# Routed experts regrouped from 128-row half-tiles to whole 256-row tiles, with tile counts, PSUM bank parity, store counts and weight-offset registers reworked to match

A Trainium2 kernel in raw Bass, reviewed for correctness before it was run.

## The reference

~~~python
import numpy as np
import jax
import jax.numpy as jnp
def _softmax(x, axis=-1):
    return jax.nn.softmax(x, axis=axis)
def _gelu(x):
    return jax.nn.gelu(x, approximate=True)
def _silu(x):
    return jax.nn.silu(x)
def _sigmoid(x):
    return jax.nn.sigmoid(x)
def _layernorm(x, axis=-1, eps=1e-05):
    m = jnp.mean(x, axis=axis, keepdims=True)
    v = jnp.var(x, axis=axis, keepdims=True)
    return (x - m) / jnp.sqrt(v + eps)
def _scatter_add(tgt, idx, src, axis=0):
    return tgt.at[idx].add(src)
def _segment_sum(src, seg, n):
    return jax.ops.segment_sum(src, seg, n)
kernel_name = 'mk_macaron_d1_jaxref_r8_ac37a9'
def setup_inputs(seed: int=0):
    np.random.seed(seed)
    _w = jnp.asarray
    def _L0_attn_setup():
        import jax, jax.numpy as jnp
        import numpy as np
        D_MODEL = 128
        NUM_HEADS = 16
        D_K = D_MODEL // NUM_HEADS
        BATCH, SEQ = (2, 256)
        key = jax.random.key(seed)
        k = jax.random.split(key, 5)
        std = np.sqrt(2.0 / (D_MODEL + D_MODEL)).astype(np.float32)
        return {'x': jax.random.normal(k[0], (BATCH, SEQ, D_MODEL), dtype=jnp.float32), 'WQ': jax.random.normal(k[1], (D_MODEL, D_MODEL), dtype=jnp.float32) * std, 'WK': jax.random.normal(k[2], (D_MODEL, D_MODEL), dtype=jnp.float32) * std, 'WV': jax.random.normal(k[3], (D_MODEL, D_MODEL), dtype=jnp.float32) * std, 'WO': jax.random.normal(k[4], (D_MODEL, D_MODEL), dtype=jnp.float32) * std}
    _L0_attn_in = _L0_attn_setup()
    def _L0_ffn_setup():
        import jax, jax.numpy as jnp
        import numpy as np
        B, T, D, H, E, TOPK = (2, 256, 128, 256, 8, 2)
        key = jax.random.key(seed)
        ks = jax.random.split(key, 5)
        s_in = 1.0 / np.sqrt(D)
        s_hid = 1.0 / np.sqrt(H)
        return {'x': jax.random.normal(ks[0], (B, T, D), dtype=jnp.float32), 'gate_w': jax.random.normal(ks[1], (E, D), dtype=jnp.float32) * s_in, 'w1': jax.random.normal(ks[2], (E, H, D), dtype=jnp.float32) * s_in, 'w2': jax.random.normal(ks[3], (E, D, H), dtype=jnp.float32) * s_hid, 'w3': jax.random.normal(ks[4], (E, H, D), dtype=jnp.float32) * s_in}
    _L0_ffn_in = _L0_ffn_setup()
    _d = {'L0_attn_x': _L0_attn_in['x'], 'L0_attn_WQ': _L0_attn_in['WQ'], 'L0_attn_WK': _L0_attn_in['WK'], 'L0_attn_WV': _L0_attn_in['WV'], 'L0_attn_WO': _L0_attn_in['WO'], 'L0_ffn_gate_w': _L0_ffn_in['gate_w'], 'L0_ffn_w1': _L0_ffn_in['w1'], 'L0_ffn_w2': _L0_ffn_in['w2'], 'L0_ffn_w3': _L0_ffn_in['w3']}
    _x0 = _d['L0_attn_x']
    _d['L0_attn_x'] = jax.random.normal(jax.random.fold_in(jax.random.key(seed), 1), (16, 256, 128), dtype=_x0.dtype)
    del _x0
    return _d
def reference(L0_attn_x, L0_attn_WQ, L0_attn_WK, L0_attn_WV, L0_attn_WO, L0_ffn_gate_w, L0_ffn_w1, L0_ffn_w2, L0_ffn_w3):
    def _L0_attn_ref(x, WQ, WK, WV, WO):
        import jax, jax.numpy as jnp
        import numpy as np
        D_MODEL = 128
        NUM_HEADS = 16
        D_K = D_MODEL // NUM_HEADS
        BATCH, SEQ = (2, 256)
        B, S, E = x.shape
        mask = jnp.where(jnp.triu(jnp.ones((S, S), dtype=bool), k=1), -jnp.inf, 0.0).astype(x.dtype)
        def heads(W):
            return (x @ W).reshape(B, S, NUM_HEADS, D_K).transpose(0, 2, 1, 3)
        Q, K, V = (heads(WQ), heads(WK), heads(WV))
        score = jnp.einsum('bhqd,bhkd->bhqk', Q, K) / jnp.sqrt(jnp.asarray(D_K, x.dtype))
        score = score + mask
        score = score - jnp.max(score, axis=-1, keepdims=True)
        score = jnp.exp(score)
        score = score / jnp.sum(score, axis=-1, keepdims=True)
        out = jnp.einsum('bhqk,bhkd->bhqd', score, V)
        out = out.transpose(0, 2, 1, 3).reshape(B, S, E)
        return out @ WO
    def _L0_ffn_ref(x, gate_w, w1, w2, w3):
        import jax, jax.numpy as jnp
        import numpy as np
        B, T, D, H, E, TOPK = (2, 256, 128, 256, 8, 2)
        b, t, d = x.shape
        flat = x.reshape(-1, d)
        probs = jax.nn.softmax(flat @ gate_w.T, axis=-1)
        weights, idx = jax.lax.top_k(probs, TOPK)
        weights = weights / jnp.sum(weights, axis=-1, keepdims=True)
        combine = jnp.sum(jax.nn.one_hot(idx, E, dtype=flat.dtype) * weights[..., None], axis=1)
        h1 = jnp.einsum('nd,ehd->neh', flat, w1)
        h3 = jnp.einsum('nd,ehd->neh', flat, w3)
        y = jnp.einsum('neh,edh->ned', jax.nn.silu(h1) * h3, w2)
        out = jnp.einsum('ned,ne->nd', y, combine)
        return out.reshape(b, t, d)
    x = L0_attn_x
    x = x + 0.5 * _L0_ffn_ref(_layernorm(x, axis=-1), L0_ffn_gate_w, L0_ffn_w1, L0_ffn_w2, L0_ffn_w3)
    x = x + _L0_attn_ref(_layernorm(x, axis=-1), L0_attn_WQ, L0_attn_WK, L0_attn_WV, L0_attn_WO)
    x = x + 0.5 * _L0_ffn_ref(_layernorm(x, axis=-1), L0_ffn_gate_w, L0_ffn_w1, L0_ffn_w2, L0_ffn_w3)
    return x
_drawn_inputs = setup_inputs
def setup_inputs(seed=0):
    import zlib
    import numpy as np
    out = dict(_drawn_inputs(seed))
    spreads = {}
    factors = {}
    for name, (base, spread) in spreads.items():
        noise = np.random.default_rng([zlib.crc32(name.encode()), seed]).standard_normal(out[name].shape)
        drawn = base * np.exp(spread * noise) if base else spread * noise
        out[name] = jnp.asarray(drawn.astype(out[name].dtype))
    for name, factor in factors.items():
        out[name] = (out[name] * factor).astype(out[name].dtype)
    return out
~~~

## The kernel before

This version passed the check below.

Parts that the change does not touch are left out, as marked.

~~~python
from contextlib import ExitStack
import numpy as np
import concourse.bass as bass
from concourse import mybir
F32 = mybir.dt.float32
F16 = mybir.dt.float16
BF16 = mybir.dt.bfloat16
I32 = mybir.dt.int32
ALU = mybir.AluOpType
ACT = mybir.ActivationFunctionType
AX = mybir.AxisListType
P = 128
D = 128
SEQ = 256
HEADS, DK = 16, 8
E, HID = 8, 256
TILES = 4
GTOK = TILES * P
CHUNKS = E * HID // P
LAG = 3
HG = 4
PAIRS = 8
HALF = 64
WSCALE = 256.0
EPS = 1e-5
NEG = -1.0e30
MLIMIT = 60000.0
SM_SCALE = DK ** -0.5
SLOTS = 256
SUB = SLOTS // 2
GROUPS = 8
ALL = GROUPS * TILES
R0 = (8, 0)
RT = (24, 20)
D0 = (0, 20, 24)
DT = (8, 4, 8)
BLOCKS = tuple(n // 2 for n in DT)
NSUB = tuple((2 * n * P + E * (SUB - 1)) // SUB for n in RT)
NT = tuple(-(-n // 2) for n in NSUB)
NTMAX = max(NT)
RTMAX = max(RT)
ESUBS = RTMAX * P // SUB
U_DENSE = (0, E * BLOCKS[0] + NT[0], E * (BLOCKS[0] + BLOCKS[1]) + sum(NT))
U_TILE = tuple(U_DENSE[s] + E * BLOCKS[s] for s in range(2))
T_DENSE = (0, BLOCKS[0], BLOCKS[0] + BLOCKS[1])
Y_TILE = (0, NT[0])
Y_DENSE = (0, E * BLOCKS[0], E * (BLOCKS[0] + BLOCKS[1]))
C0 = (0, 0, DT[1])
assert not any(n % 4 for n in U_DENSE + U_TILE + Y_TILE)
D_H = 2
D_HID = 4
D_Y = 2
D_IO = 4
D_YG = 4
D_XT = 6
COLUMNS = 40
D_S = 1
D_ST = 1
D_PT = 4
D_O = 1
def freed(n):
    return n + 1
def done(n, depth=0):
    return n + 1 + depth
def build_macaron(nc, x_in, w_up1, w_up3, w_down, w_small, out, batches):
    groups = batches * SEQ // GTOK
    assert groups == GROUPS and batches == 2 * GROUPS
    rows = [n * SLOTS for n in NT]
    sorted_x = [nc.dram_tensor(f"sorted_x{k}", (rows[k], 2 * D), F16, kind="Internal").ap() for k in range(2)]
    qk_rows = [nc.dram_tensor(f"qk_rows{k}", (P, 4, GTOK), F16, kind="Internal").ap() for k in range(2)]
    sorted_y = [nc.dram_tensor(f"sorted_y{k}", (rows[k], D), F32, kind="Internal").ap() for k in range(2)]
    ctx = ExitStack()
    with ctx:
        def sb(name, shape, dt):
            return ctx.enter_context(nc.sbuf_tensor(name, shape, dt))
        def sem(name):
            return ctx.enter_context(nc.semaphore(name))
        X = sb("X", [P, groups * TILES * D], F32)
        w1h = sb("w1h", [P, E * HID], F16)
        w1l = sb("w1l", [P, E * HID], F16)
        w3h = sb("w3h", [P, E * HID], F16)
        w3l = sb("w3l", [P, E * HID], F16)
        w2h = sb("w2h", [P, CHUNKS * D], F16)
        w2l = sb("w2l", [P, CHUNKS * D], F16)
        NSMALL = 4 * D + E
# ... lines 86 to 91 left out
        causal = sb("causal", [P, 4, P], BF16)
        causal_t = sb("causal_t", [P, 4, P], BF16)
        rank = sb("rank", [P, ALL, E], F32)
        earlier = sb("earlier", [P, P], BF16)
        ones_b = sb("ones_b", [P, P], BF16)
        zeros = sb("zeros", [P, 2 * D], F16)
        bounds = sb("bounds", [P, E, ESUBS], F32)
        before = sb("before", [P, E, E], F32)
        sub_no = sb("sub_no", [P, 2 * NTMAX, E - 1], F32)
        stats = sb("stats", [P, TILES, 6], F32)
        meanvar = sb("meanvar", [P, TILES, 2], F32)
        var_eps = sb("var_eps", [P, TILES], F32)
        minus_half = sb("minus_half", [P, TILES], F32)
        rstd = sb("rstd", [P, TILES], F32)
        xn = sb("xn", [P, TILES, D], F32)
# ... lines 107 to 118 left out
        score = sb("score", [P, ALL, E], F32)
        hot1 = sb("hot1", [P, ALL, E], F32)
        hot2 = sb("hot2", [P, ALL, E], F32)
        comb = sb("comb", [P, DT[1] + DT[2], E], F32)
        top = sb("top", [P, 6, ALL], F32)
        chosen = sb("chosen", [P, RTMAX + 1, E], BF16)
        over = sb("over", [P, E, ESUBS], F32)
        nsubs = sb("nsubs", [P, E], F32)
        shares = sb("shares", [P, E, E], F32)
        start = sb("start", [P, E], F32)
        passed = sb("passed", [P, 2 * NTMAX, E - 1], F32)
        expert = sb("expert", [P, 2 * NTMAX], F32)
        woffset = sb("woffset", [P, 2, 2 * NTMAX], I32)
        place = sb("place", [P, RTMAX, E], F32)
        rowf = sb("rowf", [P, 2, RTMAX], F32)
        row = sb("row", [P, 2, 2, RTMAX], I32)
        weight = sb("weight", [P, 2, 2, ALL], F32)
        yg = sb("yg", [P, D_YG, 2, D], F32)
        qksplit = sb("qksplit", [P, 2, 4, GTOK], F16)
        zc = sb("zc", [P, 2, 2, PAIRS, GTOK], F16)
        yb = sb("yb", [P, D_IO, 2, D], F32)
        vaug = sb("vaug", [P, 2, TILES, HEADS, 32], F32)
        negmax = sb("negmax", [P, 2, PAIRS, 2, 3], F32)
# ... lines 142 to 153 left out
        def part_of(n, shape, dt=F16):
# ... lines 155 to 160 left out
            if len(shape) == 1:
                return cols.rearrange("p (n a) -> p n a", n=n)
            return cols.rearrange("p (n a b) -> p n a b", n=n, a=shape[0])
        silu = part_of(D_H, [2 * SLOTS], F32)
        prod = part_of(D_H, [2 * SLOTS], F32)
        hidh = part_of(D_HID, [2 * SLOTS])
        hidl = part_of(D_HID, [2 * SLOTS])
        xd = part_of(2, [2, SLOTS])
        xt = part_of(D_XT, [2, SLOTS])
        bank = ctx.enter_context(nc.psum_tensor("bank", [P, 8, 512], F32))
        B_H1, B_H3, B_T = 0, 2, 5
        B_Y = 4, 7
        B_S, B_ST, B_O = 0, 2, 5
        B_M0, B_M1 = 6, 7
        t_bank = bank[:, B_T, 0:SLOTS].bitcast(F16)
        def y_half(n):
            return bank[:, B_Y[n % 2], 0:2 * D]
        def rt_bank(g):
            return bank[:, B_H1 + g % 2, :].bitcast(F16)
        def rg_bank(g):
            return bank[:, B_H3 + g % 2, 0:TILES * E]
        x_loaded = [sem(f"x_loaded{g}") for g in range(GROUPS)]
        small_loaded = sem("small_loaded")
# ... lines 184 to 262 left out
        CONSTS = 23
        block = ctx.enter_context(nc.Block())
        M0_ATT = 1
        FIRST = 10
        ROUTED = FIRST + 2
        GATED = RT[1] // TILES
        assert batches == FIRST + 6
        def m0_route(g):
            if isinstance(g, int) and g >= GATED:
# ... lines 272 to 274 left out
        def m0_use(g, which=0):
            if isinstance(g, int) and (g < 2 or g == 2 and which < 3):
                return M0_ATT + 4 * g + which
            if isinstance(g, int) and g == groups - 1 and which == 3:
                return M0_ATT + 42
            return M0_ATT + 6 * g - 6 + which + (2 if which == 3 else 0)
        def y_place(s, i):
            k = Y_TILE[s] + i
            return k % D_IO, k // D_IO
        def x_place(s, i):
            k = Y_TILE[s] + i
            return k % D_XT, k // D_XT
        def block_par(p, m):
            return (T_DENSE[p] + m) % 2
        def block_end(k):
            p = max(p for p in range(3) if T_DENSE[p] <= k)
            return U_DENSE[p] + E * (k - T_DENSE[p]) + E - 1
        def tile_unit(k):
            s = 1 if k >= Y_TILE[1] else 0
            return U_TILE[s] + k - Y_TILE[s]
        def add_units(i, q):
            return [(8 * i + 2 * q + 4 + v, (2 * q + v) % D_YG, 2 * i + (2 * q + 4 + v) // D_YG) for v in (0, 1)]
# ... lines 297 to 300 left out
        AHEAD = 4
# ... lines 302 to 317 left out
        def _(sp):
# ... lines 319 to 325 left out
            def fill(k):
                sp.dma_start(sorted_x[k].rearrange("(t p) d -> p t d", p=P),
                             zeros[:, :].unsqueeze(1).broadcast_to([P, rows[k] // P, 2 * D])).then_inc(zeroed[k], 16)
            for m in range(4):
                for n, w in enumerate((w_up1, w_up3, w_down)):
# ... lines 331 to 333 left out
            fill(0)
            def load(s, i):
                x, uses = x_place(s, i)
                k = Y_TILE[s] + i
# ... lines 338 to 341 left out
            def store(s, i):
                y, _ = y_place(s, i)
                sp.wait_ge(y_copied, done(Y_TILE[s] + i, D_Y))
                sp.dma_start(sorted_y[s][i * SLOTS:(i + 1) * SLOTS, :].rearrange("(u p) d -> p u d", p=P), yb[:, y])\
                    .then_inc(y_stored[y], 16)
            def keep_products(g, par):
                hold(sp, m0_freed, m0_use(g, 2) + 1)
# ... lines 349 to 379 left out
            def experts(s):
                sp.wait_ge(scattered[s], 16 * 2 * RT[s])
                for i in range(D_XT):
                    load(s, i)
# ... lines 384 to 413 left out
            def routed_finished(g):
                sp.wait_ge(x_sum, 2 * (RT[0] + TILES * (g + 1)))
                finished(TILES * g, TILES)
            for m in range(BLOCKS[1]):
# ... lines 418 to 426 left out
            dense_finished(2, 3)
            sp.wait_ge(out_done, 16 * (RT[1] // TILES + BLOCKS[1] + BLOCKS[2]))
        @block.gpsimd
        def _(pool):
# ... lines 431 to 433 left out
            ps.memset(ident[:, :], 0.0).then_inc(consts, 1)
            pool.wait_ge(consts, 3)
            ps.affine_select(out=ident[:, :], in_=ident[:, :], compare_op=ALU.not_equal, fill=1.0, base=0,
                             pattern=[[-1, P]], channel_multiplier=1).then_inc(consts, 1)
            pool.wait_ge(consts, 4)
            ps.tensor_copy(ident_h[:, :], ident[:, :]).then_inc(consts, 1)
            ps.tensor_copy(ident_b[:, :], ident[:, :]).then_inc(consts, 1)
            def routing_constants():
                ps.iota(rank[:, :, :], pattern=[[0, ALL], [-1, E]], base=E, channel_multiplier=0,
                        allow_small_or_imprecise_dtypes=True).then_inc(consts, 1)
                ps.memset(ones_b[:, :], 1.0).then_inc(consts, 1)
                ps.memset(earlier[:, :], 1.0).then_inc(consts, 1)
                ps.memset(chosen[:, RTMAX, :], 0.0).then_inc(consts, 1)
                ps.memset(before[:, :, :], 1.0).then_inc(consts, 1)
                ps.iota(bounds[:, :, :], pattern=[[0, E], [SUB, ESUBS]], base=0, channel_multiplier=0,
                        allow_small_or_imprecise_dtypes=True).then_inc(consts, 1)
                ps.iota(sub_no[:, :, :], pattern=[[1, 2 * NTMAX], [0, E - 1]], base=0, channel_multiplier=0,
                        allow_small_or_imprecise_dtypes=True).then_inc(consts, 1)
                ps.memset(causal[:, :, :], 0.0).then_inc(consts, 1)
                ps.memset(causal_t[:, :, :], 0.0).then_inc(consts, 1)
                pool.wait_ge(consts, 15)
                ps.affine_select(out=earlier[:, :], in_=earlier[:, :], compare_op=ALU.is_ge, fill=0.0,
                                 base=-1, pattern=[[1, P]], channel_multiplier=-1).then_inc(consts, 1)
                ps.affine_select(out=before[:, :, :], in_=before[:, :, :], compare_op=ALU.is_ge, fill=0.0,
                                 base=-1, pattern=[[1, E], [-1, E]], channel_multiplier=0).then_inc(consts, 1)
                ps.affine_select(out=causal[:, :, :], in_=causal[:, :, :], compare_op=ALU.is_ge, fill=NEG,
                                 base=0, pattern=[[0, 4], [-1, P]], channel_multiplier=1).then_inc(consts, 1)
                ps.affine_select(out=causal_t[:, :, :], in_=causal_t[:, :, :], compare_op=ALU.is_ge, fill=NEG,
                                 base=0, pattern=[[0, 4], [1, P]], channel_multiplier=-1).then_inc(consts, 1)
            def attention_constants():
                pool.wait_ge(w_lo, 13)
                for par in range(2):
                    ps.memset(zc[:, par, 0].rearrange("p a b -> p (a b)").bitcast(F32), 0.0)\
                        .then_inc(consts, 1)
                    ps.memset(zc[:, par, 1], 1.0).then_inc(consts, 1)
                ps.memset(vaug[:, :], 0.0).then_inc(vaug_set, 1)
                pool.wait_ge(vaug_set, 1)
                ps.memset(vaug[:, :, :, :, DK:DK + 1], 1.0).then_inc(vaug_set, 1)
            def layer_norm(n):
                hold(pool, ln_mean, TILES * (n + 1))
                ps.tensor_scalar(var_eps[:, :], meanvar[:, :, 1], EPS, None, ALU.add).then_inc(eps_added, 1)
                pool.wait_ge(eps_added, done(n))
                ps.tensor_tensor(rstd[:, :], var_eps[:, :], minus_half[:, :], ALU.pow).then_inc(rstd_done, 1)
            def route_norm(s, g, buf):
                n = GROUPS * s + g
                hold(pool, r_mean, TILES * (n + 1))
                ps.tensor_scalar(r_var_eps[:, buf, :], r_meanvar[:, buf, :, 1], EPS, None, ALU.add)\
                    .then_inc(r_eps_added, 1)
                pool.wait_ge(r_eps_added, done(n))
                ps.tensor_tensor(r_rstd[:, buf, :], r_var_eps[:, buf, :], minus_half[:, :], ALU.pow)\
                    .then_inc(r_rstd_done, 1)
            FREE = 12
            def batch_pace(b, u):
                pool.wait_ge(st_ready, done(PAIRS * b + u))
            def first_pace(n):
                if n >= FREE and n % 2 == 0:
                    pool.wait_ge(hi_done, done((n - FREE) * 14 // 18, D_H))
            def scatter(s, t, pace=None, ks=range(2)):
                if t == 0 and 0 in ks:
                    pool.wait_ge(rows_done, s + 1)
                    pool.wait_ge(xs_lo, GROUPS * s + (R0[s] + RT[s]) // TILES)
                    pool.wait_ge(zeroed[s], 16)
                for k in ks:
                    if pace is not None:
                        pace(2 * t + k)
                    ps.indirect_dma_start(
                        out=sorted_x[s],
                        out_offset=bass.IndirectOffsetOnAxis(ap=row[:, s, k, t:t + 1], axis=0),
                        in_=xs[:, R0[s] + t, :], in_offset=None).then_inc(scattered[s], 16)
            def gather(s, t, ks=range(2)):
                if t == 0 and 0 in ks:
                    for y in range(D_IO):
                        pool.wait_ge(y_stored[y], 16 + 16 * (sum(NT[:s + 1]) // D_IO))
                before_this = RT[0] * s + t - D_YG
                if before_this >= 0:
                    pool.wait_ge(x_sum, 2 * (before_this + 1))
                for k in ks:
                    ps.indirect_dma_start(
                        out=yg[:, t % D_YG, k, :], out_offset=None, in_=sorted_y[s],
                        in_offset=bass.IndirectOffsetOnAxis(ap=row[:, s, k, t:t + 1], axis=0))\
                        .then_inc(gathered[t % D_YG], 16)
            routing_constants()
            for g in range(GROUPS):
                route_norm(0, g, g % 4)
            for t in range(RT[0]):
                scatter(0, t, first_pace)
            attention_constants()
# ... lines 521 to 555 left out
            while sent < 2 * RT[1]:
                pool.wait_ge(hi_done, done(U_DENSE[1] + unit, D_H))
                scatter(1, sent // 2, ks=[sent % 2])
                sent += 1
                unit += 1
            for t in range(RT[1]):
                pool.wait_ge(y_added, done(Y_DENSE[2] + 3 + 13 * t // 10, D_Y))
                gather(1, t)
        @block.scalar
        def _(act):
# ... lines 566 to 608 left out
            def hidden_high(n):
                act.wait_ge(prod_done, done(n, D_H))
                act.wait_ge(y_ready, freed(n))
                s_.activation(hidh[:, n % D_HID], prod[:, n % D_H], ACT.Copy).then_inc(hi_done, 1)
            def y_copy(s, i):
                y, uses = y_place(s, i)
                n = U_TILE[s] + i
                act.wait_ge(y_ready, done(n, D_HID))
                act.wait_ge(y_stored[y], 16 + 16 * uses)
                s_.activation(yb[:, y].rearrange("p a b -> p (a b)"), y_half(n), ACT.Copy)\
                    .then_inc(y_copied, 1)
# ... lines 620 to 765 left out
        def _(dve):
# ... lines 767 to 827 left out
            links = [0]
            def link(ins):
                ins.then_inc(gate_step, 1)
                links[0] += 1
# ... lines 832 to 841 left out
            def second(t0, n, s=None):
                ts = slice(t0, t0 + n)
                link(v_.scalar_tensor_tensor(masked[:, ts, :], hot1[:, ts, :], NEG, logit[:, ts, :],
                                             ALU.mult, ALU.add))
                first(masked, 2, 3, hot2, t0, n)
                if s is not None:
                    routed = slice(R0[s], R0[s] + RT[s])
                    v_.tensor_tensor(chosen[:, RTMAX - RT[s]:RTMAX, :], hot1[:, routed, :], hot2[:, routed, :],
                                     ALU.add).then_inc(hot_done, 1)
                v_.tensor_tensor(top[:, 4, ts], top[:, 0, ts], top[:, 2, ts], ALU.subtract)\
                    .then_inc(gate_diff, 1)
            def places(s):
                n = RT[s]
                dve.wait_ge(m0_ready, done(M0_SUMS[s]))
                total = bank[:, B_M0, n * E:(n + 1) * E]
                link(v_.tensor_tensor(over[:, :, :], total.unsqueeze(2).broadcast_to([P, E, ESUBS]),
                                      bounds[:, :, :], ALU.is_gt))
                link(v_.tensor_reduce(nsubs[:, :], over[:, :, :], AX.X, ALU.add))
                link(v_.tensor_tensor(shares[:, :, :], nsubs[:, :].unsqueeze(1).broadcast_to([P, E, E]),
                                      before[:, :, :], ALU.mult))
                link(v_.tensor_reduce(start[:, :], shares[:, :, :], AX.X, ALU.add))
                v_.scalar_tensor_tensor(place[:, 0:n, :],
                                        start[:, :].unsqueeze(1).broadcast_to([P, n, E]), float(SUB),
                                        bank[:, B_M0, 0:n * E].rearrange("p (a b) -> p a b", b=E),
                                        ALU.mult, ALU.add).then_inc(m0_freed, 1)
            def rows_of_tokens(s):
                n = RT[s]
                dve.wait_ge(m0_freed, M0_SUMS[s] + 1)
                for k, hot in enumerate((hot1, hot2)):
                    link(v_.tensor_tensor(score[:, 0:n, :], hot[:, R0[s]:R0[s] + n, :], place[:, 0:n, :], ALU.mult))
                    link(v_.tensor_reduce(rowf[:, k, 0:n], score[:, 0:n, :], AX.X, ALU.add))
                v_.tensor_scalar(row[:, s, :, 0:n], rowf[:, :, 0:n], 1.0, None, ALU.mult).then_inc(rows_done, 1)
            def tile_experts(s):
                n = 2 * NT[s]
                link(v_.tensor_tensor(passed[:, 0:n, :], sub_no[:, 0:n, :],
                                      start[:, 1:E].unsqueeze(1).broadcast_to([P, n, E - 1]),
                                      ALU.is_ge))
                link(v_.tensor_reduce(expert[:, 0:n], passed[:, 0:n, :], AX.X, ALU.add))
                v_.tensor_scalar(woffset[:, s, 0:n], expert[:, 0:n], float(HID), None, ALU.mult)\
                    .then_inc(tiles_done, 1)
            def weights(use, s, t0, n):
                ts = slice(t0, t0 + n)
                dve.wait_ge(gate_tanh, use + 1)
                link(v_.tensor_scalar(weight[:, s, 0, ts], top[:, 5, ts], 1.0, 0.25 / WSCALE,
                                      ALU.add, ALU.mult))
                link(v_.tensor_scalar(weight[:, s, 1, ts], top[:, 5, ts], -1.0, -0.25 / WSCALE,
                                      ALU.add, ALU.mult))
            def combine(p):
                n, s = DT[p], min(p, 1)
                ts, cs = slice(D0[p], D0[p] + n), slice(C0[p], C0[p] + n)
                link(v_.tensor_tensor(comb[:, cs, :], hot1[:, ts, :], bc(weight[:, s, 0, ts], n), ALU.mult))
                link(v_.tensor_tensor(score[:, ts, :], hot2[:, ts, :], bc(weight[:, s, 1, ts], n), ALU.mult))
                v_.tensor_tensor(comb[:, cs, :], comb[:, cs, :], score[:, ts, :], ALU.add)\
                    .then_inc(comb_done, 1)
            def low_part(n):
                q = n % D_HID
                dve.wait_ge(hi_done, done(n, D_H))
                dve.wait_ge(y_ready, freed(n))
                v_.tensor_tensor(hidl[:, q], prod[:, n % D_H], hidh[:, q], ALU.subtract)\
                    .then_inc(lo_done, 1)
            def product(n):
                dve.wait_ge(h3_ready, done(n))
                dve.wait_ge(silu_done, done(n, D_H))
                dve.wait_ge(hi_done, freed(n))
                dve.wait_ge(lo_done, freed(n))
                v_.scalar_tensor_tensor(prod[:, n % D_H], bank[:, B_H3 + n % 2, :], 1.0 / WSCALE,
                                        silu[:, n % D_H], ALU.mult, ALU.mult).then_inc(prod_done, 1)
            def add(s, t, buf, uses):
                dve.wait_ge(gathered[buf], 32 * (unit_count(s, buf) + uses + 1))
                tile = R0[s] + t
                for k in range(2):
                    v_.scalar_tensor_tensor(x_tile(tile), yg[:, buf, k, :],
                                            weight[:, s, k, bass.ds(tile, 1)],
                                            x_tile(tile), ALU.mult, ALU.add).then_inc(x_sum, 1)
                    dve.wait_ge(x_sum, 2 * (RT[0] * s + t) + k + 1)
            def dense_add(s, m, e):
                n = U_DENSE[s] + E * m + e
# ... lines 919 to 921 left out
                for u in range(2):
# ... lines 923 to 926 left out
                    v_.scalar_tensor_tensor(x_tile(D0[s] + 2 * m + u), y[:, u * D:(u + 1) * D],
                                            comb[:, C0[s] + 2 * m + u, e:e + 1],
                                            x_tile(D0[s] + 2 * m + u), ALU.mult, ALU.add)\
                        .then_inc(xd_sum if u == 0 else y_added, 1)
            def experts(s, beside=None, dense_next=False):
                for i in range(LAG, NT[s]):
# ... lines 933 to 997 left out
            def k_low(G, par):
                dve.wait_ge(m0_hi, done(3 * G + 2))
                v_.scalar_tensor_tensor(qksplit[:, par, 3, :], bank[:, B_M0, :], 1.0 / WSCALE,
                                        qksplit[:, par, 2, :], ALU.mult, ALU.subtract).then_inc(m0_freed, 1)
            def row_max(b, q, k, b0=B_S):
                dve.wait_ge(s_ready, done(PAIRS * b + k))
                v_.tensor_reduce(negmax[:, q % 2, k],
                                 bank[:, b0:b0 + 2, 0:384].rearrange("p a (s k) -> p a s k", k=P),
                                 AX.X, ALU.max, negate=True).then_inc(s_reduced, 1)
            def combine_max(b, q):
                dve.wait_ge(s_reduced, done(PAIRS * b + PAIRS - 1, D_S))
# ... lines 1009 to 1022 left out
            def x_add(b, u0, tail=False):
                dve.wait_ge(m1_ready, done(u0 + (3 if tail else 4)))
                v_.scalar_tensor_tensor(x_tile(2 * (b - 1), 2), bank[:, B_M1, 0:2 * D], 1.0 / WSCALE,
                                        x_tile(2 * (b - 1), 2), ALU.mult, ALU.add).then_inc(m1_freed, 1)
            def step(b, q, G, prev=True, adds=(), route=None, buf=None):
                first = late(b) > 0
# ... lines 1029 to 1184 left out
        def _(pe):
# ... lines 1186 to 1188 left out
            def x_transpose(n, use):
# ... lines 1190 to 1194 left out
                last.then_inc(m0_ready, 1)
            def split_product(dst, ah, al, bh, bl):
                t_.matmul(dst, ah, bh, start=True, stop=False)
                t_.matmul(dst, ah, bl, start=False, stop=False)
# ... lines 1199 to 1239 left out
            def sums(s):
# ... lines 1241 to 1247 left out
                for t in range(n):
                    last = t_.matmul(dst[:, (t + 1) * E:], ones_b[:, :],
                                     chosen[:, RTMAX - n + t, :].unsqueeze(1).broadcast_to([P, n - t, E]),
                                     start=False, stop=t == n - 1, skip_group_check=True)
                last.then_inc(m0_ready, 1)
            def block_parts(p, m):
                if T_DENSE[p] + m > 0:
                    pe.wait_ge(t_copied, T_DENSE[p] + m)
                for h in range(2):
                    for u in range(2):
                        c0 = h * SLOTS + u * P
                        last = t_.transpose(t_bank[:, c0:c0 + P],
                                            xs[:, bass.ds(D0[p] + 2 * m + u, 1), h * D:(h + 1) * D]
                                            .rearrange("p a b -> p (a b)"), ident_h[:, :])
                last.then_inc(t_ready, 1)
            column_regs = [pe.alloc_register(f"weight_column{k}") for k in range(COLUMNS)]
            columns = [None] * (2 * NTMAX)
            def weight_columns(s, k0, k1):
                r0 = k0 % COLUMNS
                pe.load(column_regs[r0:r0 + k1 - k0], woffset[0:1, s, k0:k1])
                for k in range(k0, k1):
                    columns[k] = pe.snap(column_regs[k % COLUMNS], min_val=0, max_val=(E - 1) * HID)
            def dense_up(p, m, e, between=None):
                n, par = U_DENSE[p] + E * m + e, block_par(p, m)
                pe.wait_ge(t_copied, done(T_DENSE[p] + m))
                for ready, read, b0, wh, wl in ((h1_ready, silu_done, B_H1, w1h, w1l),
                                                (h3_ready, prod_done, B_H3, w3h, w3l)):
                    pe.wait_ge(read, freed(n))
                    for c in range(2):
                        cols = slice(e * HID + c * P, e * HID + (c + 1) * P)
                        last = split_product(bank[:, b0 + n % 2, c * SLOTS:(c + 1) * SLOTS],
                                             wh[:, cols], wl[:, cols], xd[:, par, 0], xd[:, par, 1])
                    last.then_inc(ready, 1)
                    if between is not None and ready is h1_ready:
                        between()
            def tile_up(s, i, between=None):
                n = U_TILE[s] + i
                x, uses = x_place(s, i)
                pe.wait_ge(xt_loaded[x], 16 * (uses + 1))
                for ready, read, b0, wh, wl in ((h1_ready, silu_done, B_H1, w1h, w1l),
                                                (h3_ready, prod_done, B_H3, w3h, w3l)):
                    pe.wait_ge(read, freed(n))
                    for u in range(2):
                        for c in range(2):
                            cols = bass.ds(columns[2 * i + u] + c * P, P)
                            s0 = c * SLOTS + u * SUB
                            toks = slice(u * SUB, (u + 1) * SUB)
                            last = split_product(bank[:, b0 + n % 2, s0:s0 + SUB], wh[:, cols], wl[:, cols],
                                                 xt[:, x, 0, toks], xt[:, x, 1, toks])
                    last.then_inc(ready, 1)
                    if between is not None and ready is h1_ready:
                        between()
            def down(n, offsets):
                q = n % D_HID
                pe.wait_ge(hi_done, done(n, D_H))
                pe.wait_ge(lo_done, done(n, D_H))
                for u in range(2):
                    dst = y_half(n)[:, u * D:(u + 1) * D]
                    for c in range(2):
                        toks = slice(c * SLOTS + u * P, c * SLOTS + (u + 1) * P)
                        cols = bass.ds(offsets[u] + c * D, D)
                        hh, hl = hidh[:, q, toks], hidl[:, q, toks]
                        t_.matmul(dst, hh, w2h[:, cols], start=c == 0, stop=False)
                        t_.matmul(dst, hh, w2l[:, cols], start=False, stop=False)
                        last = t_.matmul(dst, hl, w2h[:, cols], start=False, stop=c == 1)
                last.then_inc(y_ready, 1)
            def tile_down(s, i):
                if i < 2:
                    pe.wait_ge(y_added, done(Y_DENSE[s + 1] - 2 + i, D_Y))
                pe.wait_ge(y_copied, freed(Y_TILE[s] + i))
                down(U_TILE[s] + i, columns[2 * i:2 * i + 2])
            def dense_down(p, m, e):
                if p == 1 and m == 0 and e == 1:
                    pe.wait_ge(m1_freed, M1_TAIL + 4)
                if p == 2 and m == 0 and e < 2:
                    pe.wait_ge(y_copied, done(Y_TILE[1] + NT[1] - 2 + e, D_Y))
                pe.wait_ge(y_added, freed(Y_DENSE[p] + E * m + e))
                down(U_DENSE[p] + E * m + e, [e * HID] * 2)
            def experts(s, beside=None, dense_next=False):
                for i in range(NT[s]):
                    if 2 * (i + LAG) == COLUMNS < 2 * NT[s]:
                        weight_columns(s, COLUMNS, 2 * NT[s])
                    tile_down(s, i)
                    if i + LAG < NT[s]:
                        tile_up(s, i + LAG, (lambda: block_parts(2, 0))
                                if dense_next and i + LAG == NT[s] - 1 else None)
                    elif dense_next:
                        dense_up(2, 0, i + LAG - NT[s])
                    if beside:
                        beside(i + LAG)
            def dense(p, beside=None):
                for m in range(BLOCKS[p]):
                    final = m == BLOCKS[p] - 1
                    for e in range(E):
                        x, later = divmod(e + LAG, E)
                        dense_down(p, m, e)
                        if not final:
                            dense_up(p, m + x, later, (lambda: block_parts(p, m + 1)) if e == 0 else None)
                        elif not x:
                            dense_up(p, m, later)
# ... lines 1348 to 1359 left out
            sums(0)
            block_parts(0, 0)
            pe.wait_ge(rg_copied, GROUPS)
            for i in range(LAG):
                pe.wait_ge(w_lo, 4 + 3 * (i // 2))
                dense_up(0, 0, i)
            pe.wait_ge(tiles_done, 1)
            for k in range(0, COLUMNS, COLUMNS // 2):
                weight_columns(0, k, k + COLUMNS // 2)
            pe.wait_ge(w_lo, 13)
            dense(0)
            pe.wait_ge(m0_freed, M0_ATT)
            WQ, WK, WV, WO = (slice(k * D, (k + 1) * D) for k in range(4))
            def project(G, par, which):
                use = m0_use(G, 1 + which)
                pe.wait_ge(m0_freed, use)
                if which < 2:
                    w = (WQ, WK)[which]
                    last = split_product(bank[:, B_M0, :], wsh[:, w], wsl[:, w], xh[:, par, :], xl[:, par, :])
                else:
                    for t in range(TILES):
                        toks = slice(t * P, (t + 1) * P)
                        last = split_product(bank[:, B_M0, toks], xh[:, par, toks], xl[:, par, toks],
                                             wsh[:, WV], wsl[:, WV])
                last.then_inc(m0_ready, 1)
            def side(a):
                return slice(HALF * a, HALF * (a + 1))
            def score_products(b, q, u, G_z=None, b0=B_S, spare=0):
                par, e = (q // 2) % 2, q % 2
                if G_z is not None and u % 4 == 0:
# ... lines 1390 to 1399 left out
            def causal_ends(dst):
                return dst[:, 0:384].rearrange("p (s k) -> p s k", k=P)[:, 0:3:2, :]
            def score_masks(b0=B_S):
                for a in range(2):
                    last = t_.matmul(causal_ends(bank[:, b0 + a, :]), ident_b[:, :], causal[:, 0:2, :],
# ... lines 1405 to 1523 left out
            for k in range(AHEAD):
                score_products(1, 1, k, None, score_banks(k), 1)
                score_masks(score_banks(k))
                if k == 1:
                    pe.wait_ge(vaug_set, 2)
                    pe.wait_ge(y_copied, done(NT[0] - 1, D_Y))
                    max_transpose(0, 0, 0)
            for b in range(batches):
                step(b, b % 4, b // 2, prev=b > 0, route=b // 2 - 1 if b % 2 and b > 1 else None)
            values(batches - 1, 3, 3)
            pe.wait_ge(tiles_done, 2)
            weight_columns(1, 0, COLUMNS // 2)
            o_back(batches, 0, M1_TAIL, 0)
            block_parts(1, 0)
            o_back(batches, 0, M1_TAIL, 1)
            weight_columns(1, COLUMNS // 2, COLUMNS)
            pe.wait_ge(exp_done, done(PAIRS * batches - 1, D_ST))
            dense_up(1, 0, 0)
            o_transpose(M1_TAIL + 2)
            dense_up(1, 0, 1)
            o_project(M1_TAIL + 3)
            dense_up(1, 0, 2)
# ... lines 1546 to 1553 left out
_INS = ("x_in", "w_up1", "w_up3", "w_down", "w_small")
def kernel(L0_attn_x, L0_attn_WQ, L0_attn_WK, L0_attn_WV, L0_attn_WO, L0_ffn_gate_w, L0_ffn_w1,
# ... lines 1556 to 1568 left out
    args = [nc.dram_tensor(n, arrays[n].shape, F32, kind="ExternalInput").ap() for n in _INS]
    out = nc.dram_tensor("out", (batches * SEQ, D), F32, kind="ExternalOutput").ap()
# ... lines 1571 to 1574 left out
~~~

## The change

The change gives every 256-row tile of sorted tokens a single expert, so expert segments start on multiples of SLOTS rather than SUB. Each tile then needs one weight offset and 256-column up matmuls, and all offsets of a stage fit in one register load. Tile counts become NT = (31, 27), no longer multiples of four. For that reason the y bank choice and the gather's wait for stored tiles are rewritten, and the scatter pacing is retuned.

~~~diff
--- before.py
+++ after.py
@@ -26,35 +26,31 @@
 NEG = -1.0e30
 MLIMIT = 60000.0
 SM_SCALE = DK ** -0.5
 SLOTS = 256
-SUB = SLOTS // 2
 GROUPS = 8
 ALL = GROUPS * TILES
 R0 = (8, 0)
 RT = (24, 20)
 D0 = (0, 20, 24)
 DT = (8, 4, 8)
 BLOCKS = tuple(n // 2 for n in DT)
-NSUB = tuple((2 * n * P + E * (SUB - 1)) // SUB for n in RT)
-NT = tuple(-(-n // 2) for n in NSUB)
+NT = tuple((2 * n * P + E * (SLOTS - 1)) // SLOTS for n in RT)
 NTMAX = max(NT)
 RTMAX = max(RT)
-ESUBS = RTMAX * P // SUB
+ETILES = RTMAX * P // SLOTS
 U_DENSE = (0, E * BLOCKS[0] + NT[0], E * (BLOCKS[0] + BLOCKS[1]) + sum(NT))
 U_TILE = tuple(U_DENSE[s] + E * BLOCKS[s] for s in range(2))
 T_DENSE = (0, BLOCKS[0], BLOCKS[0] + BLOCKS[1])
 Y_TILE = (0, NT[0])
 Y_DENSE = (0, E * BLOCKS[0], E * (BLOCKS[0] + BLOCKS[1]))
 C0 = (0, 0, DT[1])
-assert not any(n % 4 for n in U_DENSE + U_TILE + Y_TILE)
 D_H = 2
 D_HID = 4
 D_Y = 2
 D_IO = 4
 D_YG = 4
 D_XT = 6
-COLUMNS = 40
 D_S = 1
 D_ST = 1
 D_PT = 4
 D_O = 1
@@ -94,11 +90,11 @@
         rank = sb("rank", [P, ALL, E], F32)
         earlier = sb("earlier", [P, P], BF16)
         ones_b = sb("ones_b", [P, P], BF16)
         zeros = sb("zeros", [P, 2 * D], F16)
-        bounds = sb("bounds", [P, E, ESUBS], F32)
+        bounds = sb("bounds", [P, E, ETILES], F32)
         before = sb("before", [P, E, E], F32)
-        sub_no = sb("sub_no", [P, 2 * NTMAX, E - 1], F32)
+        tile_no = sb("tile_no", [P, NTMAX, E - 1], F32)
         stats = sb("stats", [P, TILES, 6], F32)
         meanvar = sb("meanvar", [P, TILES, 2], F32)
         var_eps = sb("var_eps", [P, TILES], F32)
         minus_half = sb("minus_half", [P, TILES], F32)
@@ -121,15 +117,15 @@
         hot2 = sb("hot2", [P, ALL, E], F32)
         comb = sb("comb", [P, DT[1] + DT[2], E], F32)
         top = sb("top", [P, 6, ALL], F32)
         chosen = sb("chosen", [P, RTMAX + 1, E], BF16)
-        over = sb("over", [P, E, ESUBS], F32)
-        nsubs = sb("nsubs", [P, E], F32)
+        over = sb("over", [P, E, ETILES], F32)
+        ntiles = sb("ntiles", [P, E], F32)
         shares = sb("shares", [P, E, E], F32)
         start = sb("start", [P, E], F32)
-        passed = sb("passed", [P, 2 * NTMAX, E - 1], F32)
-        expert = sb("expert", [P, 2 * NTMAX], F32)
-        woffset = sb("woffset", [P, 2, 2 * NTMAX], I32)
+        passed = sb("passed", [P, NTMAX, E - 1], F32)
+        expert = sb("expert", [P, NTMAX], F32)
+        woffset = sb("woffset", [P, 2, NTMAX + 1], I32)
         place = sb("place", [P, RTMAX, E], F32)
         rowf = sb("rowf", [P, 2, RTMAX], F32)
         row = sb("row", [P, 2, 2, RTMAX], I32)
         weight = sb("weight", [P, 2, 2, ALL], F32)
@@ -173,9 +169,9 @@
         B_S, B_ST, B_O = 0, 2, 5
         B_M0, B_M1 = 6, 7
         t_bank = bank[:, B_T, 0:SLOTS].bitcast(F16)
         def y_half(n):
-            return bank[:, B_Y[n % 2], 0:2 * D]
+            return bank[:, B_Y[(n - (U_DENSE[1] if n >= U_DENSE[1] else 0)) % 2], 0:2 * D]
         def rt_bank(g):
             return bank[:, B_H1 + g % 2, :].bitcast(F16)
         def rg_bank(g):
             return bank[:, B_H3 + g % 2, 0:TILES * E]
@@ -280,8 +276,10 @@
             return M0_ATT + 6 * g - 6 + which + (2 if which == 3 else 0)
         def y_place(s, i):
             k = Y_TILE[s] + i
             return k % D_IO, k // D_IO
+        def stores(s, y):
+            return (sum(NT[:s + 1]) + D_IO - 1 - y) // D_IO
         def x_place(s, i):
             k = Y_TILE[s] + i
             return k % D_XT, k // D_XT
         def block_par(p, m):
@@ -444,11 +442,11 @@
                 ps.memset(ones_b[:, :], 1.0).then_inc(consts, 1)
                 ps.memset(earlier[:, :], 1.0).then_inc(consts, 1)
                 ps.memset(chosen[:, RTMAX, :], 0.0).then_inc(consts, 1)
                 ps.memset(before[:, :, :], 1.0).then_inc(consts, 1)
-                ps.iota(bounds[:, :, :], pattern=[[0, E], [SUB, ESUBS]], base=0, channel_multiplier=0,
+                ps.iota(bounds[:, :, :], pattern=[[0, E], [SLOTS, ETILES]], base=0, channel_multiplier=0,
                         allow_small_or_imprecise_dtypes=True).then_inc(consts, 1)
-                ps.iota(sub_no[:, :, :], pattern=[[1, 2 * NTMAX], [0, E - 1]], base=0, channel_multiplier=0,
+                ps.iota(tile_no[:, :, :], pattern=[[1, NTMAX], [0, E - 1]], base=0, channel_multiplier=0,
                         allow_small_or_imprecise_dtypes=True).then_inc(consts, 1)
                 ps.memset(causal[:, :, :], 0.0).then_inc(consts, 1)
                 ps.memset(causal_t[:, :, :], 0.0).then_inc(consts, 1)
                 pool.wait_ge(consts, 15)
@@ -481,14 +479,14 @@
                     .then_inc(r_eps_added, 1)
                 pool.wait_ge(r_eps_added, done(n))
                 ps.tensor_tensor(r_rstd[:, buf, :], r_var_eps[:, buf, :], minus_half[:, :], ALU.pow)\
                     .then_inc(r_rstd_done, 1)
-            FREE = 12
+            FREE = 8
             def batch_pace(b, u):
                 pool.wait_ge(st_ready, done(PAIRS * b + u))
             def first_pace(n):
                 if n >= FREE and n % 2 == 0:
-                    pool.wait_ge(hi_done, done((n - FREE) * 14 // 18, D_H))
+                    pool.wait_ge(hi_done, done((n - FREE) * 7 // 10, D_H))
             def scatter(s, t, pace=None, ks=range(2)):
                 if t == 0 and 0 in ks:
                     pool.wait_ge(rows_done, s + 1)
                     pool.wait_ge(xs_lo, GROUPS * s + (R0[s] + RT[s]) // TILES)
@@ -502,9 +500,9 @@
                         in_=xs[:, R0[s] + t, :], in_offset=None).then_inc(scattered[s], 16)
             def gather(s, t, ks=range(2)):
                 if t == 0 and 0 in ks:
                     for y in range(D_IO):
-                        pool.wait_ge(y_stored[y], 16 + 16 * (sum(NT[:s + 1]) // D_IO))
+                        pool.wait_ge(y_stored[y], 16 + 16 * stores(s, y))
                 before_this = RT[0] * s + t - D_YG
                 if before_this >= 0:
                     pool.wait_ge(x_sum, 2 * (before_this + 1))
                 for k in ks:
@@ -853,16 +851,16 @@
             def places(s):
                 n = RT[s]
                 dve.wait_ge(m0_ready, done(M0_SUMS[s]))
                 total = bank[:, B_M0, n * E:(n + 1) * E]
-                link(v_.tensor_tensor(over[:, :, :], total.unsqueeze(2).broadcast_to([P, E, ESUBS]),
+                link(v_.tensor_tensor(over[:, :, :], total.unsqueeze(2).broadcast_to([P, E, ETILES]),
                                       bounds[:, :, :], ALU.is_gt))
-                link(v_.tensor_reduce(nsubs[:, :], over[:, :, :], AX.X, ALU.add))
-                link(v_.tensor_tensor(shares[:, :, :], nsubs[:, :].unsqueeze(1).broadcast_to([P, E, E]),
+                link(v_.tensor_reduce(ntiles[:, :], over[:, :, :], AX.X, ALU.add))
+                link(v_.tensor_tensor(shares[:, :, :], ntiles[:, :].unsqueeze(1).broadcast_to([P, E, E]),
                                       before[:, :, :], ALU.mult))
                 link(v_.tensor_reduce(start[:, :], shares[:, :, :], AX.X, ALU.add))
                 v_.scalar_tensor_tensor(place[:, 0:n, :],
-                                        start[:, :].unsqueeze(1).broadcast_to([P, n, E]), float(SUB),
+                                        start[:, :].unsqueeze(1).broadcast_to([P, n, E]), float(SLOTS),
                                         bank[:, B_M0, 0:n * E].rearrange("p (a b) -> p a b", b=E),
                                         ALU.mult, ALU.add).then_inc(m0_freed, 1)
             def rows_of_tokens(s):
                 n = RT[s]
@@ -871,10 +869,10 @@
                     link(v_.tensor_tensor(score[:, 0:n, :], hot[:, R0[s]:R0[s] + n, :], place[:, 0:n, :], ALU.mult))
                     link(v_.tensor_reduce(rowf[:, k, 0:n], score[:, 0:n, :], AX.X, ALU.add))
                 v_.tensor_scalar(row[:, s, :, 0:n], rowf[:, :, 0:n], 1.0, None, ALU.mult).then_inc(rows_done, 1)
             def tile_experts(s):
-                n = 2 * NT[s]
-                link(v_.tensor_tensor(passed[:, 0:n, :], sub_no[:, 0:n, :],
+                n = NT[s]
+                link(v_.tensor_tensor(passed[:, 0:n, :], tile_no[:, 0:n, :],
                                       start[:, 1:E].unsqueeze(1).broadcast_to([P, n, E - 1]),
                                       ALU.is_ge))
                 link(v_.tensor_reduce(expert[:, 0:n], passed[:, 0:n, :], AX.X, ALU.add))
                 v_.tensor_scalar(woffset[:, s, 0:n], expert[:, 0:n], float(HID), None, ALU.mult)\
@@ -1259,15 +1257,15 @@
                         last = t_.transpose(t_bank[:, c0:c0 + P],
                                             xs[:, bass.ds(D0[p] + 2 * m + u, 1), h * D:(h + 1) * D]
                                             .rearrange("p a b -> p (a b)"), ident_h[:, :])
                 last.then_inc(t_ready, 1)
-            column_regs = [pe.alloc_register(f"weight_column{k}") for k in range(COLUMNS)]
-            columns = [None] * (2 * NTMAX)
-            def weight_columns(s, k0, k1):
-                r0 = k0 % COLUMNS
-                pe.load(column_regs[r0:r0 + k1 - k0], woffset[0:1, s, k0:k1])
-                for k in range(k0, k1):
-                    columns[k] = pe.snap(column_regs[k % COLUMNS], min_val=0, max_val=(E - 1) * HID)
+            column_regs = [pe.alloc_register(f"weight_column{k}") for k in range(NTMAX)]
+            columns = [None] * NTMAX
+            def weight_columns(s):
+                n = NT[s]
+                pe.wait_ge(tiles_done, s + 1)
+                pe.load(column_regs[:n], woffset[0:1, s, 0:n])
+                columns[:n] = [pe.snap(r, min_val=0, max_val=(E - 1) * HID) for r in column_regs[:n]]
             def dense_up(p, m, e, between=None):
                 n, par = U_DENSE[p] + E * m + e, block_par(p, m)
                 pe.wait_ge(t_copied, done(T_DENSE[p] + m))
                 for ready, read, b0, wh, wl in ((h1_ready, silu_done, B_H1, w1h, w1l),
@@ -1286,27 +1284,24 @@
                 pe.wait_ge(xt_loaded[x], 16 * (uses + 1))
                 for ready, read, b0, wh, wl in ((h1_ready, silu_done, B_H1, w1h, w1l),
                                                 (h3_ready, prod_done, B_H3, w3h, w3l)):
                     pe.wait_ge(read, freed(n))
-                    for u in range(2):
-                        for c in range(2):
-                            cols = bass.ds(columns[2 * i + u] + c * P, P)
-                            s0 = c * SLOTS + u * SUB
-                            toks = slice(u * SUB, (u + 1) * SUB)
-                            last = split_product(bank[:, b0 + n % 2, s0:s0 + SUB], wh[:, cols], wl[:, cols],
-                                                 xt[:, x, 0, toks], xt[:, x, 1, toks])
+                    for c in range(2):
+                        cols = bass.ds(columns[i] + c * P, P)
+                        last = split_product(bank[:, b0 + n % 2, c * SLOTS:(c + 1) * SLOTS],
+                                             wh[:, cols], wl[:, cols], xt[:, x, 0], xt[:, x, 1])
                     last.then_inc(ready, 1)
                     if between is not None and ready is h1_ready:
                         between()
-            def down(n, offsets):
+            def down(n, offset):
                 q = n % D_HID
                 pe.wait_ge(hi_done, done(n, D_H))
                 pe.wait_ge(lo_done, done(n, D_H))
                 for u in range(2):
                     dst = y_half(n)[:, u * D:(u + 1) * D]
                     for c in range(2):
                         toks = slice(c * SLOTS + u * P, c * SLOTS + (u + 1) * P)
-                        cols = bass.ds(offsets[u] + c * D, D)
+                        cols = bass.ds(offset + c * D, D)
                         hh, hl = hidh[:, q, toks], hidl[:, q, toks]
                         t_.matmul(dst, hh, w2h[:, cols], start=c == 0, stop=False)
                         t_.matmul(dst, hh, w2l[:, cols], start=False, stop=False)
                         last = t_.matmul(dst, hl, w2h[:, cols], start=False, stop=c == 1)
@@ -1314,20 +1309,18 @@
             def tile_down(s, i):
                 if i < 2:
                     pe.wait_ge(y_added, done(Y_DENSE[s + 1] - 2 + i, D_Y))
                 pe.wait_ge(y_copied, freed(Y_TILE[s] + i))
-                down(U_TILE[s] + i, columns[2 * i:2 * i + 2])
+                down(U_TILE[s] + i, columns[i])
             def dense_down(p, m, e):
                 if p == 1 and m == 0 and e == 1:
                     pe.wait_ge(m1_freed, M1_TAIL + 4)
                 if p == 2 and m == 0 and e < 2:
                     pe.wait_ge(y_copied, done(Y_TILE[1] + NT[1] - 2 + e, D_Y))
                 pe.wait_ge(y_added, freed(Y_DENSE[p] + E * m + e))
-                down(U_DENSE[p] + E * m + e, [e * HID] * 2)
+                down(U_DENSE[p] + E * m + e, e * HID)
             def experts(s, beside=None, dense_next=False):
                 for i in range(NT[s]):
-                    if 2 * (i + LAG) == COLUMNS < 2 * NT[s]:
-                        weight_columns(s, COLUMNS, 2 * NT[s])
                     tile_down(s, i)
                     if i + LAG < NT[s]:
                         tile_up(s, i + LAG, (lambda: block_parts(2, 0))
                                 if dense_next and i + LAG == NT[s] - 1 else None)
@@ -1362,11 +1355,9 @@
             pe.wait_ge(rg_copied, GROUPS)
             for i in range(LAG):
                 pe.wait_ge(w_lo, 4 + 3 * (i // 2))
                 dense_up(0, 0, i)
-            pe.wait_ge(tiles_done, 1)
-            for k in range(0, COLUMNS, COLUMNS // 2):
-                weight_columns(0, k, k + COLUMNS // 2)
+            weight_columns(0)
             pe.wait_ge(w_lo, 13)
             dense(0)
             pe.wait_ge(m0_freed, M0_ATT)
             WQ, WK, WV, WO = (slice(k * D, (k + 1) * D) for k in range(4))
@@ -1530,14 +1521,12 @@
                     max_transpose(0, 0, 0)
             for b in range(batches):
                 step(b, b % 4, b // 2, prev=b > 0, route=b // 2 - 1 if b % 2 and b > 1 else None)
             values(batches - 1, 3, 3)
-            pe.wait_ge(tiles_done, 2)
-            weight_columns(1, 0, COLUMNS // 2)
+            weight_columns(1)
             o_back(batches, 0, M1_TAIL, 0)
             block_parts(1, 0)
             o_back(batches, 0, M1_TAIL, 1)
-            weight_columns(1, COLUMNS // 2, COLUMNS)
             pe.wait_ge(exp_done, done(PAIRS * batches - 1, D_ST))
             dense_up(1, 0, 0)
             o_transpose(M1_TAIL + 2)
             dense_up(1, 0, 1)
~~~

## The check

The check is the build for the chip, then a run in the instruction-level simulator with its race detector on. The run must end, and the outputs must be finite and agree with the reference within bounds. The ways it can end:

A. it passes
B. a data race: two accesses to the same memory (SBUF, PSUM or DRAM) that nothing orders, a PSUM bank conflict among them
C. a semaphore race: a wait that different increments can meet, or an increment or clear that is not ordered with a wait and can change what the wait sees
D. deadlock or hang: instructions wait on each other for ever, whether the build finds the cycle, the simulator stops, or the run times out
E. NaN or inf turns up in an output or on the way
F. wrong values: finite, but they differ from the reference by more than the check allows
G. a read of memory that was never written or still holds another tile's data, or an access out of bounds
H. the build refuses the kernel: no space, an operand or instruction that the hardware rules do not allow, or a check of the builder such as low-precision accumulation
I. the chip stops the program with an error

## The review, before the run

**Counts.** `NT` becomes (8184//256, 7160//256) = (31, 27). `U_DENSE` = (0, 63, 106), `U_TILE` = (32, 79), `Y_TILE` = (0, 31). The dropped assert guaranteed multiples of four, so everything keyed on `n % 2` or `n % 4` is suspect.

**Capacity.**
- The sum of ceil(c_e/256) over 8 experts is at most 31 for 6144 assignments and 27 for 5120.
- `sorted_x`, `sorted_y` and `fill` all use `rows = NT * SLOTS`, so scatter indices stay in range and padding rows are zero.
- `ETILES` = 12 covers one expert taking all 3072 tokens.
- `start * float(SLOTS)` agrees with `bounds` stepping by SLOTS. Unused trailing tiles get an expert of at most 7, so offsets stay at or below 1792, the `max_val` of the snap.

**Y banks (4 and 7).** PE, ACT and evidently DVE choose the bank through `y_half`.
- Stage 0 tiles: unit 32 is in bank 4 and waits for dense add 30, also bank 4. Unit 33 pairs with dense 31 in bank 7.
- The last tile, unit 62, is now in bank 4 instead of bank 7. PE's `wait_ge(y_copied, done(NT[0] - 1, D_Y))` covers both banks before `max_transpose`.
- Dense 1: unit 63 maps to 63−63 = 0, bank 4. Unit 64 maps to bank 7, which is `B_M1`. The guard `if p == 1 and m == 0 and e == 1` on `m1_freed` therefore still protects the right unit; plain `n % 2` would have broken it.
- Stage 1 tiles: unit 79 (16, bank 4) waits for dense 46 = unit 77 (14, bank 4). Unit 80 pairs with unit 78 in bank 7.
- Dense 2: unit 106 (43, bank 7) waits for tile 56 = unit 104 (41, bank 7). Unit 107 pairs with unit 105 in bank 4.

**H banks, silu, prod, hid.** Unit 63 now starts on banks 1 and 3 instead of 0 and 2. PE waits for the last `exp_done` before `dense_up(1, 0, 0)`, which should leave the score banks free whatever the parity. Going into attention, the last `tile_down` waits for `hi_done` and `lo_done` of unit 62, so all four h banks have been read. The rings take their index from `n`, and `freed`/`done` count units, so an odd start does no harm.

**Stores.** `stores(0, y)` = 8, 8, 8, 7 (sum 31) and `stores(1, y)` = 15, 15, 14, 14 (sum 58). The gather waits for exactly `16 + 16 * stores`, with the initial 16 that `y_copy` also assumes. The old `sum // D_IO` would have been one short on some slots. For k = 31, `y_place` gives slot 3 with 7 earlier uses, which matches.

**Loads.** `x_place` and `tile_unit` derive from `Y_TILE`. The x ring of 6 was already unaligned at 28.

**Weight offsets.** `weight_columns(s)` now holds the `tiles_done` wait, `s + 1`, at both call sites. It needs 31 registers against 40 before. Reloading them for stage 1 is safe because PE runs in order. A load of 31 registers is larger than the earlier 20, and a builder limit below 31 is the one build risk.

**Matmuls.** `tile_up` now has the shape of `dense_up`: two 256-column groups in one bank, each finished before the next starts. `down` reads w2 at `offset + c * D`, and e·256 + c·128 is the right chunk. `dense_down` passes a plain integer.

**Pacing.** The last paced scatter, n = 46, waits for unit 38·7//10 = 26. That is a dense unit issued before any `tile_up` needs scattered rows, so no cycle forms.

**SBUF.** `bounds`, `over`, `tile_no`, `passed` and `woffset` all shrink. The iota patterns match the new shapes, and the `consts` and `link` counts do not change.

**Numerics.** The same split products are summed; only row placement differs.

**Least trusted place.** It is the unseen attention prologue. A wait there on the last-but-one tile for bank 4 would now be one tile early. The visible wait names the last tile, and `tile_down` order covers the h banks.

A 82%, B 6%, C 1%, D 4%, E 1%, F 2%, G 1%, H 3%, I 0%

Forecast: A

## The result

The version passed the check. It also gave the right result on a Trainium2 chip.

## An earlier try

An earlier version of this change failed with a data race:

~~~text
PsumBankConflict: PSUM bank conflict (core 0): PE WRITE(bank) and the earlier DVE READ(bank) both use PSUM bank 7, partitions 0-31, and nothing orders them: the earlier instruction is DVE instruction #900 and engine PE is only synchronized with DVE instructions through #898. Two engines may not access one 2048-byte PSUM bank within the same 32-partition quadrant at the same time, reads included and whether or not their bytes overlap (here partitions 0-127 on DVE and 0-127 on PE): the bank is one single-ported RAM per partition and the hardware does not arbitrate. On trn2 the NEFF runs to completion and NRT reports TRAINIUM_NC_ERROR_TYPE_PSUM_COLLISION (NRT_EXEC_COMPLETED_WITH_ERR, code 1004), a colliding read can return corrupted data and a colliding Activation or DVE write is mostly dropped; measured for every pairing of a PE write, an Activation read or write and a DVE read or write in one block, clean across quadrants and across banks. Order the two with a semaphore wait, or put them on different banks. (neuron-cc's scheduler fences such pairs, in a pass concourse does not run; Tile serializes the accesses to each PSUM bank.)
[cut]
~~~

From that version to this one:

~~~diff
--- before.py
+++ after.py
@@ -164,19 +164,19 @@
         xd = part_of(2, [2, SLOTS])
         xt = part_of(D_XT, [2, SLOTS])
         bank = ctx.enter_context(nc.psum_tensor("bank", [P, 8, 512], F32))
         B_H1, B_H3, B_T = 0, 2, 5
         B_Y = 4, 7
         B_S, B_ST, B_O = 0, 2, 5
         B_M0, B_M1 = 6, 7
         t_bank = bank[:, B_T, 0:SLOTS].bitcast(F16)
         def y_half(n):
-            return bank[:, B_Y[n % 2], 0:2 * D]
+            return bank[:, B_Y[(n - (U_DENSE[1] if n >= U_DENSE[1] else 0)) % 2], 0:2 * D]
         def rt_bank(g):
             return bank[:, B_H1 + g % 2, :].bitcast(F16)
         def rg_bank(g):
             return bank[:, B_H3 + g % 2, 0:TILES * E]
         x_loaded = [sem(f"x_loaded{g}") for g in range(GROUPS)]
         small_loaded = sem("small_loaded")
         w_loaded = [sem(f"w_loaded{k}") for k in range(12)]
         w_hi = sem("w_hi")
         w_lo = sem("w_lo")
~~~

## Why

**The y bank at the start of the second stage.** This is the place an earlier try decides. The new tile counts are `NT` = (31, 27), so `U_DENSE[1]` = 8·4 + 31 = 63, which is odd.

`dense_down(1, 0, 0)` is unit 63 and `dense_down(1, 0, 1)` is unit 64. With `B_Y[n % 2]`, unit 63 falls on bank 7, which is also `B_M1`. `x_add` on DVE reads that bank: `bank[:, B_M1, 0:2 * D]`. The wait that protects it stands only at e == 1: `if p == 1 and m == 0 and e == 1:` followed by `pe.wait_ge(m1_freed, M1_TAIL + 4)`.

Unit 63 would therefore write bank 7 one unit before PE reaches that `m1_freed` wait. The try with that line failed with a PE write against an earlier DVE read of bank 7, with PE synchronized only through DVE #898 while the read was #900. The only difference between the two versions is the body of `y_half`. Subtracting `U_DENSE[1]` puts unit 63 in bank 4 and unit 64 in bank 7, behind its guard. The message names no source line, so that the read is the tail `x_add` is a reading of the code.

**The seam made by the subtraction.** The last stage 0 tile, unit 62, and unit 63 now both use bank 4, back to back. Between them PE executes `pe.wait_ge(y_copied, done(NT[0] - 1, D_Y))`, which is 31 copies plus the two starting credits. ACT has then read unit 62 before PE reaches the second dense phase. A wait for one tile fewer would not cover the read of unit 62 in bank 4 (not run).

**The other bank handovers.** These waits are expressed two units back, so either parity satisfies them.
- Units 32 and 33 wait for dense adds 30 and 31.
- Units 79 and 80 wait for adds 46 and 47, which are units 77 and 78.
- Units 106 and 107 wait for tile copies 56 and 57, which are units 104 and 105.

**Store counts.** 31 tiles over four slots give 8, 8, 8, 7 stores, and 58 give 15, 15, 14, 14. `stores(s, y)` returns these numbers. The old `sum(NT[:s + 1]) // D_IO` gives 7 and 14 for every slot. The gather would then not wait for tiles 28, 29 and 30 in stage 0, nor for the last two tiles in stage 1 (not run).

**Capacity.** 6144 assignments over eight experts need at most floor(8184 / 256) = 31 tiles, and 5120 need at most 27. `ETILES` = 12 covers 3072 tokens on one expert. `bounds`, `start * float(SLOTS)` and the single offset per tile all use the same unit. Leaving SUB in the factor on `start` would put rows under the wrong expert's weights, and leaving it in `bounds` would count too many tiles and could push rows past the end of `sorted_x` (not run).

**Pacing.** Pool waits before scatter step 46 for unit 38·7 // 10 = 26. Units 0 to 31 are dense and need no scattered rows. A factor near 1 would ask for unit 38, a routed tile. Its rows are loaded only after SP's `sp.wait_ge(scattered[s], 16 * 2 * RT[s])`, and Pool issues the remaining scatters after that pace wait, so the two would hang (not run).

**Weight offsets.** One load of 31 registers replaces loads of up to 20, and the build accepted it. The `tiles_done` wait now sits inside `weight_columns`, so both stages keep it.

**Not settled.** No run isolates the store count, the pacing or the dropped register reload. The tail of the attention phase is partly left out.

## On a chip

A simulator pass alone leaves open real timing. PSUM collisions, which the Trainium skill's PSUM page says the hardware neither arbitrates nor stalls, are covered by the simulator's race detector, as the message of the earlier try shows. Here the version also gave the right result on a Trainium2 chip; how many runs or input draws that covers is not shown.

## The review in hindsight

The review was right, and the deciding step was to compute `U_DENSE[1]` = 63 and follow units 63 and 64 through `y_half` to a bank with another owner. It wrote that the guard "still protects the right unit; plain `n % 2` would have broken it", which is the conflict the earlier try reported on bank 7.

It also checked the seam in the other direction. Since the parity restarts, unit 62 and unit 63 share bank 4, and the review named the `y_copied` wait that comes between them, though it did not say outright that the two units share a bank. Its store counts were worked per slot instead of being trusted to the formula.

The two doubts it left open, the size of the register load and the unseen attention prologue, were closed by the build and by the runs.

## What to carry to other kernels

When a change turns a count that was a multiple of the ring depth into an arbitrary one, recompute the absolute bank or slot of the first unit after every phase boundary. Waits written as "two units back" survive a parity flip where the two units take their bank from the same parity count, with no restart between them, but a wait attached to a fixed trip, such as e == 1, does not if that trip changes banks. The order has to hold per PSUM bank and 32-partition quadrant, as the Trainium skill's PSUM page states. Recheck each floor division of a total over slots, and where the total need not be a multiple of the slot count, use a count per slot.
